# A change to a kernel

A Trainium2 kernel in raw Bass. Each change is traced through the code before it is run; then its result is given, and at the end why.

## The inputs

The reference program's inputs, by name, type and shape:

~~~text
x: float32 [16, 128, 128]
ctx_2048: float32 [16, 128, 256]
mask_S_fk1: float32 [128]
mask_S_fk0: float32 [128]
L0_xattn_Wq: float32 [128, 1024]
L0_xattn_Wk: float32 [256, 1024]
L0_xattn_Wv: float32 [256, 1024]
L0_xattn_Wo: float32 [1024, 128]
L0_xattn_bo: float32 [128]
L0_xattn_token_indices_A: int32 [2]
L0_xattn_token_indices_B: int32 [2]
L1_xattn_Wq: float32 [128, 1024]
L1_xattn_Wk: float32 [256, 1024]
L1_xattn_Wv: float32 [256, 1024]
L1_xattn_Wo: float32 [1024, 128]
L1_xattn_bo: float32 [128]
L1_xattn_token_indices_A: int32 [2]
L1_xattn_token_indices_B: int32 [2]
L2_xattn_wq: float32 [128, 128]
L2_xattn_wk: float32 [256, 32]
L2_xattn_wv: float32 [256, 32]
L2_xattn_wo: float32 [128, 128]
L2_xattn_norm_w: float32 [128]
L3_xattn_Wq: float32 [128, 1024]
L3_xattn_Wk: float32 [256, 1024]
L3_xattn_Wv: float32 [256, 1024]
L3_xattn_Wo: float32 [1024, 128]
L3_xattn_bo: float32 [128]
L3_xattn_token_indices_A: int32 [2]
L3_xattn_token_indices_B: int32 [2]
~~~

## The kernel

This version passes the check below. Parts that the changes do not touch are left out, as marked.

~~~python
from contextlib import ExitStack
import concourse.bass as bass
from concourse import mybir
F32 = mybir.dt.float32
F32R = mybir.dt.float32r
ALU = mybir.AluOpType
ACT = mybir.ActivationFunctionType
AX = mybir.AxisListType
P = 128
B, T, C = 16, 128, 128
CT, KT = 256, 2
HEADS, HD = 16, 64
INNER = HEADS * HD
PAIRS = HEADS // 2
KV, RD = 4, 8
REP = HEADS // KV
GB = 2
G = B // GB
GT = GB * T
SLOTS = 8
SUPPRESS = 20.0
EPS = 1e-5
FAR = 3.4e38
CHUNK = 3 * 256
WV0 = 4 * CHUNK
WCOLS = WV0 + KT * INNER
WIDE = 3
NARROW_AT = 2 * G
LAST_AT = 3 * G
def build_program(nc, x, ctx_in, masks, tokens, wq, wk, wv, wo, bo, nwq, nwk, nwv, nwo, nw, out):
    with ExitStack() as stack:
        def sb(name, shape, dt=F32):
            return stack.enter_context(nc.sbuf_tensor(name, shape, dt))
        def sem(name):
            return stack.enter_context(nc.semaphore(name))
# ... lines 36 to 45 left out
        v_sb = sb("v_sb", [P, GB, INNER])
# ... lines 47 to 53 left out
        mean_w = sb("mean_w", [P, 1])
        alpha = sb("alpha", [P, T], F32R)
        sel = sb("sel", [P, WIDE, T], F32R)
        bias = sb("bias", [P, WIDE, T])
        bo_sb = sb("bo_sb", [P, WIDE])
        nw_sb = sb("nw_sb", [P, 1])
        eps_sb = sb("eps_sb", [P, 1])
        nw_h, nw_l = sb("nw_h", [P, 8, P], F32R), sb("nw_l", [P, 8, P], F32R)
        nwo_h, nwo_l = sb("nwo_h", [P, REP, C], F32R), sb("nwo_l", [P, REP, C], F32R)
        sq = sb("sq", [P, B * T])
        last_x = sb("last_x", [P, GT])
        result_sb = sq
        root = sb("root", [P, B])
# ... lines 67 to 84 left out
        NK = KV * GT
        NK_AT = [0, 2 * GT * PAIRS - NK]
        nk_h, nk_l = ([k[:, at:at + NK].rearrange("p (g t) -> p g t", g=KV) for at in NK_AT]
                      for k in (k_hf, k_lf))
        nq_h, nq_l = ([q[:, e * REP * GT:(e + 1) * REP * GT].rearrange("p (r t) -> p r t", r=REP)
                       for e in range(2)] for q in (q_hf, q_lf))
        nv = [v_sb[:, e, 0:GB * P].rearrange("p (b n) -> p b n", b=GB) for e in range(2)]
        def bank(name):
            return stack.enter_context(nc.psum_tensor(name, [P, 512], F32))
        ps_s = [bank("ps_s0"), bank("ps_s1")]
        ps_t = bank("ps_t")
        ps_o = bank("ps_o")
        ps_k = bank("ps_k")
        ps_q = bank("ps_q")
        ps_v = bank("ps_v")
# ... lines 100 to 110 left out
        k_ready, k_hi, k_lo = sem("k_ready"), sem("k_hi"), sem("k_lo")
        q_ready, q_hi, q_lo = sem("q_ready"), sem("q_hi"), sem("q_lo")
        v_ready, v_copied = sem("v_ready"), sem("v_copied")
        nk_ready, nk_hi, nk_lo = sem("nk_ready"), sem("nk_hi"), sem("nk_lo")
        nq_ready, nq_hi, nq_lo = sem("nq_ready"), sem("nq_hi"), sem("nq_lo")
# ... lines 116 to 134 left out
        sq_ready, mean_ready, root_ready = sem("sq_ready"), sem("mean_ready"), sem("root_ready")
        inv_ready, peak_ready = sem("inv_ready"), sem("peak_ready")
        fin_t, fin_copied, stored = sem("fin_t"), sem("fin_copied"), sem("stored")
        def wait(eng, semaphore, value):
            if not isinstance(value, int) or value > 0:
                eng.wait_ge(semaphore, value)
        PIECES = {"wide": {0: [("k", 2, 0)], 1: [("v", 0, 0), ("q", 2, 0)], 2: [("k", 3, 0)],
                           3: [("v", 1, 0), ("q", 3, 0)], 4: [("k", 0, 1)], 5: [("v", 2, 0), ("q", 0, 1)],
                           6: [("k", 1, 1)], 7: [("q", 1, 1), ("v", 3, 0)]},
                  "narrow": {2: [("nv", 0, 0)], 4: [("nk", 0, 1)], 5: [("nq", 0, 1)], 7: [("nq", 1, 1)]}}
        FIRST_PIECES = [("k", 0), ("q", 0), ("k", 1), ("q", 1)]
        TLAG, PLAG, OLAG = 2, 3, 4
        XS_AT = 4
        UPDATE_AT = 5
        REFRESH = {0: 0, 3: 1, 5: 2, 6: 3, 7: 4}
        REFRESH_5 = 3
        REFRESH_WO = {1: 0, 3: 1, 5: 2, 7: 3}
        EARLY = 2 * (G - 2)
        MEAN_AT = 6
        def pieces(u, cur, nxt):
            found = []
            for kind, mine, ahead in (("wide", cur == "wide", nxt == "wide"),
                                      ("narrow", cur == "narrow", nxt == "narrow")):
                found += [p for p in PIECES[kind].get(u, ()) if (ahead if p[2] else mine)]
            return found
        def chunk(t, c):
            if c < 4:
                return t[:, c * CHUNK:(c + 1) * CHUNK]
            n = KT * INNER // 2
            return t[:, WV0 + (c - 4) * n:WV0 + (c - 3) * n]
        def o_bank(kind, step_of_slot, u):
            turns = kind == "narrow" and not (isinstance(step_of_slot, int) and step_of_slot == LAST_AT - 1)
            return ps_k if turns and u % 2 else ps_o
        def nk_bank(g):
            return ps_k if isinstance(g, int) and g == 0 else ps_v
        def raw(layer, c):
            if layer == 0 and c == 2:
                return probsT[:, :, :, :].rearrange("p r h t -> p (r h t)")[:, 0:CHUNK]
            turn = (c + (c > 2)) % 2 if layer == 0 else c % 2
            return w_raw[:, turn, 0:CHUNK if c < 4 else KT * INNER // 2]
        def raw_free(layer, c):
            if layer == 0:
                return {3: 1, 4: 2, 5: 4}.get(c, 0)
            return 6 * layer + max(c - 1, 0)
        def step_cols(g):
            return bass.ds(g * GT, GT)
        def walk(eng, step):
            w, n = "wide", "narrow"
            step(0, 0, 0, 0, None, w, w)
            with eng.Fori(1, G - 2) as s:
                step(s, s, s, 0, w, w, w)
            step(G - 2, G - 2, G - 2, 0, w, w, w)
            step(G - 1, G - 1, G - 1, 0, w, w, w)
            step(G, G, 0, 1, w, w, w)
            with eng.Fori(G + 1, 2 * G - 1) as s:
                step(s, s, s - G, 1, w, w, w)
            step(2 * G - 1, 2 * G - 1, G - 1, 1, w, w, n)
            step(NARROW_AT, 2 * G, 0, None, w, n, n)
            step(NARROW_AT + 1, 2 * G, 1, None, n, n, n)
            with eng.Fori(1, G // 2 - 1) as i:
                for e in range(2):
                    step(2 * i + (NARROW_AT + e), 2 * G, 2 * i + e, None, n, n, n, e)
            step(LAST_AT - 2, 2 * G, G - 2, None, n, n, n)
            step(LAST_AT - 1, 2 * G, G - 1, None, n, n, w)
            step(LAST_AT, 2 * G, 0, 2, n, w, w)
            with eng.Fori(1, G - 1) as g:
                step(g + LAST_AT, g + 2 * G, g, 2, w, w, w)
            step(4 * G - 1, 3 * G - 1, G - 1, 2, w, w, None)
        block = stack.enter_context(nc.Block())
        @block.sync
        def _(sp):
            def load_chunk(layer, c):
                wait(sp, w_hi, raw_free(layer, c))
                wait(sp, w_lo, raw_free(layer, c))
                dst = raw(layer, c)
                if c < 4:
                    cols = slice(256 * c, 256 * c + 256)
                    dst = dst.rearrange("p (m n) -> p m n", m=3)
                    sp.dma_start(dst[:, 0:KT, :],
                                 wk[layer].rearrange("(k p) n -> p k n", p=P)[:, :, cols]).then_inc(w_loaded[c], 16)
                    sp.dma_start(dst[:, KT, :], wq[layer, :, cols]).then_inc(w_loaded[c], 16)
                else:
                    sp.dma_start(dst.rearrange("p (k n) -> p k n", k=KT),
                                 wv[layer].rearrange("(k p) n -> p k n", p=P)[:, :, 512 * (c - 4):512 * (c - 3)])\
                      .then_inc(w_loaded[c], 16)
            def load_wo(layer, part):
                wait(sp, wo_hi, 4 * layer + part - 1)
                wait(sp, wo_lo, 4 * layer + part - 1)
                sp.dma_start(wo_raw[:, part % 2, :, :],
                             wo[layer, 256 * part:256 * part + 256].rearrange("(a p) n -> p a n", p=P))\
                  .then_inc(wo_loaded[part], 16)
            def load_cv(g, b, after):
                if after is not None:
                    wait(sp, after[0], after[1])
                for dst, src in ((cv_h, c_h), (cv_l, c_l)):
                    sp.dma_start(dst[:, b, :, :].bitcast(F32), src[:, :, bass.ds(g * GT + b * T, T)].bitcast(F32))\
                      .then_inc(cv_loaded[b], 16)
            def refresh(layer):
                s = G * layer + G - 1
                sp.wait_ge(q_ready, 4 * s + 1)
                sp.wait_ge(k_ready, 4 * s + 1)
                load_chunk(layer + 1, 0)
                for b in range(GB):
                    load_cv(G - 1, b, (v_ready, 4 * s - 1 + b))
                sp.wait_ge(q_ready, 4 * s + 2)
                sp.wait_ge(k_ready, 4 * s + 2)
                load_chunk(layer + 1, 1)
                sp.wait_ge(q_ready, 4 * s + 3)
                sp.wait_ge(k_ready, 4 * s + 3)
                load_chunk(layer + 1, 2)
                sp.wait_ge(q_ready, 4 * s + 4)
                sp.wait_ge(k_ready, 4 * s + 4)
                load_chunk(layer + 1, 3)
                sp.wait_ge(v_ready, 4 * s + 2)
                load_chunk(layer + 1, 4)
                load_cv(0, 0, (v_ready, 4 * s + 3))
                sp.wait_ge(y_ready, 4 * s + 1)
                load_wo(layer + 1, 0)
                load_cv(0, 1, (v_ready, 4 * s + 4))
                load_chunk(layer + 1, 5)
                for part in range(1, 4):
                    sp.wait_ge(y_ready, 4 * s + part + 1)
                    load_wo(layer + 1, part)
            for h in range(2):
                sp.dma_start(ctx_raw[h].rearrange("p (b c) -> p b c", c=CT),
                             ctx_in[8 * h:8 * h + 8].rearrange("b t c -> t b c")).then_inc(ctx_loaded[h], 16)
# ... lines 261 to 308 left out
            def store(g):
                wait(sp, fin_copied, g + 1)
                sp.dma_start(out[bass.ds(g * GB, GB)].rearrange("b t c -> t b c"),
                             result_sb[:, step_cols(g)].rearrange("p (b c) -> p b c", b=GB)).then_inc(stored, 16)
# ... lines 313 to 333 left out
            def clear(ap):
                cleared[0] += 1
                pool.memset(ap.bitcast(F32), 0.0).then_inc(k_cleared, 1)
                pool.wait_ge(k_cleared, cleared[0])
# ... lines 338 to 342 left out
            def norm(n, ring):
                wait(pool, rden_ready, n + 1)
                p = probs[:, ring, :, :]
                pool.tensor_tensor(p, p, rden[:, ring, :].unsqueeze(2).to_broadcast([P, 4, T]), ALU.mult)\
                    .then_inc(norm_done, 1)
            def squares(t, g):
                wait(pool, x_updated, t)
                xg = xT[:, step_cols(g)]
                pool.tensor_tensor(sq[:, step_cols(g)], xg, xg, ALU.mult).then_inc(sq_ready, 1)
            def clear_parity(t, e, after):
                wait(pool, scores_ready, 8 * t + after)
                for k in (k_hf, k_lf):
                    clear(k[:, NK_AT[e]:NK_AT[e] + NK])
# ... lines 356 to 378 left out
        def _(pe):
            def three(out_ap, lhs, rhs, first, last):
                (a_h, a_l), (b_h, b_l) = lhs, rhs
                pe.matmul(out_ap, a_h, b_l, start=first, stop=False, skip_group_check=True)
                pe.matmul(out_ap, a_l, b_h, start=False, stop=False, skip_group_check=True)
                return pe.matmul(out_ap, a_h, b_h, start=False, stop=last, skip_group_check=True)
# ... lines 385 to 407 left out
            def weights_wait(chunks):
                pe.wait_ge(w_hi, chunks)
                pe.wait_ge(w_lo, chunks)
# ... lines 411 to 430 left out
            def v_piece(t, s, i):
                b, half = i % 2, i // 2
                wait(pe, v_copied, 4 * s + i)
                wait(pe, cv_loaded[b], 32 * (t + 1))
                for k in range(KT):
                    at = WV0 + half * KT * 512 + k * 512
                    mm = three(ps_v[:, :], (cv_h[:, b, k, :], cv_l[:, b, k, :]),
                               (w_h[:, at:at + 512], w_l[:, at:at + 512]), k == 0, k == KT - 1)
                mm.then_inc(v_ready, 1)
            def nk_piece(g):
                wait(pe, nk_hi, g)
                wait(pe, nk_lo, g)
                dst = nk_bank(g)[:, 0:GT]
                for k in range(KT):
                    mm = three(dst, (nw_h[:, 4 + k, :], nw_l[:, 4 + k, :]),
                               (c_h[:, k, step_cols(g)], c_l[:, k, step_cols(g)]), k == 0, k == KT - 1)
                mm.then_inc(nk_ready, 1)
            def nq_piece(t, g, half):
                wait(pe, nq_hi, 2 * g + half)
                wait(pe, nq_lo, 2 * g + half)
                wait(pe, xs_hi, t + 1)
                wait(pe, xs_lo, t + 1)
                for i in range(2):
                    r = 2 * half + i
                    mm = three(ps_q[:, i * GT:(i + 1) * GT], (nw_h[:, r, :], nw_l[:, r, :]),
                               (xs_h[:, :], xs_l[:, :]), True, True)
                mm.then_inc(nq_ready, 1)
            def nv_piece(t, g):
                wait(pe, nv_copied, g)
                for b in range(GB):
                    wait(pe, cv_loaded[b], 32 * (t + 1))
                    for k in range(KT):
                        mm = three(ps_v[:, b * P:(b + 1) * P], (cv_h[:, b, k, :], cv_l[:, b, k, :]),
                                   (nw_h[:, 6 + k, :], nw_l[:, 6 + k, :]), k == 0, k == KT - 1)
                mm.then_inc(nv_ready, 1)
            def scores_wide(n, s, u):
                jj, b = u // 2, u % 2
# ... lines 468 to 471 left out
                for p in range(2):
                    pair, tok = 2 * jj + p, slice(b * T, (b + 1) * T)
                    mm = three(ps_s[u % 2][:, p * 2 * T:(p + 1) * 2 * T].rearrange("p (h t) -> p h t", h=2),
                               (q_h[:, pair, tok], q_l[:, pair, tok]),
                               (k_h[:, pair, :, tok], k_l[:, pair, :, tok]), True, True)
                mm.then_inc(scores_ready, 1)
            def scores_narrow(n, g, e, u):
                r, b = u // 2, u % 2
                wait(pe, exp_done, n - 1)
                if u == 0:
                    wait(pe, nk_hi, g + 1)
                    wait(pe, nk_lo, g + 1)
                if u in (0, 4):
                    wait(pe, nq_hi, 2 * g + u // 4 + 1)
                    wait(pe, nq_lo, 2 * g + u // 4 + 1)
                tok = slice(b * T, (b + 1) * T)
                three(ps_s[u % 2][:, :].rearrange("p (h t) -> p h t", h=4),
                      (nq_h[e][:, r, tok], nq_l[e][:, r, tok]),
                      (nk_h[e][:, :, tok], nk_l[e][:, :, tok]), True, True).then_inc(scores_ready, 1)
            def transposes(n, u):
                wait(pe, norm_done, n + 1)
                wait(pe, pt_copied, n)
                for h in range(4):
                    mm = pe.transpose(ps_t[:, h * T:(h + 1) * T], probs[:, u % 4, h, :], ident[:, :])
                mm.then_inc(pt_ready, 1)
            def weigh(n, t, u, kind, e, v_count):
                wait(pe, pt_copied, n + 1)
                bk = o_bank(kind, t, u)
                turns = kind == "narrow" and not (isinstance(t, int) and (t == LAST_AT - 1 or
                                                                          t == NARROW_AT and u == 0))
                wait(pe, o_hi, n - turns)
                wait(pe, o_lo, n - turns)
                if kind == "narrow" and isinstance(t, int) and t == NARROW_AT and u == 1:
                    pe.wait_ge(root_ready, 1)
                wait(pe, v_copied if kind == "wide" else nv_copied, v_count)
                jj, b = u // 2, u % 2
                for h in range(4):
                    if kind == "wide":
                        a, p = h % 2, h // 2
                        at = (4 * jj + h) * HD
                        mm = pe.matmul(bk[a * HD:(a + 1) * HD, p * T:(p + 1) * T], v_sb[:, b, at:at + HD],
                                       probsT[:, u % 2, h, :], start=True, stop=True)
                    else:
                        mm = pe.matmul(bk[32 * h:32 * h + 32, 0:T], nv[e][:, b, 32 * h:32 * h + 32],
                                       probsT[:, u % 2, h, :], start=True, stop=True)
                mm.then_inc(o_ready, 1)
            def y_piece(t, jj, kind, n_wo):
                wait(pe, o_hi, 8 * t + 2 * jj + 2)
                wait(pe, o_lo, 8 * t + 2 * jj + 2)
                if jj == 0:
                    wait(pe, x_updated, t)
                if kind == "wide":
                    pe.wait_ge(wo_hi, n_wo)
                    pe.wait_ge(wo_lo, n_wo)
                    for a in range(2):
                        mm = three(ps_y[:, 0:GT], (wo_h[:, 2 * jj + a, :], wo_l[:, 2 * jj + a, :]),
                                   (o_h[:, jj % 2, a, :], o_l[:, jj % 2, a, :]), jj + a == 0, jj + a == 4)
                else:
                    mm = three(ps_y[:, 0:GT], (nwo_h[:, jj, :], nwo_l[:, jj, :]),
                               (o_h[:, jj % 2, 0, :], o_l[:, jj % 2, 0, :]), jj == 0, jj == 3)
                mm.then_inc(y_ready, 1)
            def means(bk, first, last):
                pe.wait_ge(sq_ready, (last + 1) // GB)
                for b in range(first, last):
                    mm = pe.matmul(bk[:, b:b + 1], sq[:, b * T:(b + 1) * T], mean_w[:, :], start=True, stop=True)
                mm.then_inc(mean_ready, 1)
            def result(g):
                wait(pe, x_updated, g + (LAST_AT + 1))
                for b in range(GB):
                    mm = pe.transpose(ps_v[:, b * P:(b + 1) * P], last_x[:, b * T:(b + 1) * T], ident[:, :])
                mm.then_inc(fin_t, 1)
            def step(t, s, g, layer, prv, cur, nxt, e=None):
                first = isinstance(s, int) and isinstance(g, int) and g == 0
# ... lines 545 to 549 left out
                for u in range(SLOTS):
# ... lines 551 to 557 left out
                    for what, i, ahead in pieces(u, cur, nxt):
# ... lines 559 to 567 left out
                        elif what == "q":
# ... lines 569 to 572 left out
                            if cur == "narrow" and i == 0:
                                pe.wait_ge(nq_hi, 2 * G)
                                pe.wait_ge(nq_lo, 2 * G)
                            q_piece(t + ahead, s_next if ahead else s, i)
                        elif what == "v":
                            if first:
                                weights_wait(6 * layer + 5 + i // 2)
                            if i == 0 and prv == "narrow":
                                pe.wait_ge(nv_copied, G)
                            if i == 3 and layer == 2 and not first:
                                wait(pe, fin_copied, g)
                            v_piece(t, s, i)
                        elif what == "nk":
                            if cur == "wide":
                                pe.wait_ge(k_hi, 8 * G)
                                pe.wait_ge(k_lo, 8 * G)
                                pe.wait_ge(nw_hi, 2)
                                pe.wait_ge(nw_lo, 2)
                            else:
                                wait(pe, nv_copied, g + 1)
                            nk_piece(g_next)
                        elif what == "nq":
                            if cur == "wide" and i == 0:
                                pe.wait_ge(q_hi, 8 * G)
                                pe.wait_ge(q_lo, 8 * G)
                            nq_piece(t + 1, g_next, i)
                        elif what == "nv":
                            if first:
                                pe.wait_ge(v_copied, 8 * G)
                            elif not isinstance(t, int) or t > NARROW_AT + 1:
                                pe.wait_ge(root_ready, 2)
                            nv_piece(t, g)
                    if u == MEAN_AT and isinstance(t, int) and t == NARROW_AT - 1:
                        pe.wait_ge(nk_hi, 1)
                        pe.wait_ge(nk_lo, 1)
                        means(ps_k, 0, EARLY)
                    if u == MEAN_AT and isinstance(t, int) and t == NARROW_AT + 1:
                        pe.wait_ge(nk_hi, 3)
                        pe.wait_ge(nk_lo, 3)
                        means(ps_v, EARLY, B)
                    if u % 2 == 0 and (u == 6 or prv):
                        jj = (u // 2 + 1) % 4
                        if u == 6:
                            y_piece(t, 0, cur, None if layer is None else 4 * layer + 1 if first
                                    else 4 * layer + 4)
                        else:
                            y_piece(t - 1, jj, prv, 4 * (layer + 1) if layer is not None and not first
                                    else 4 * layer if layer is not None and prv == "wide" else 8)
                    if not (prv is None and u < PLAG):
# ... lines 622 to 624 left out
                            count = 4 * s + (2 * (m // 4) + m % 2 + 1 if m >= 0 else 0)
                        else:
                            count = g + 1 if m >= 0 else (G if cur == "wide" else g)
                        weigh(n - PLAG, t if m >= 0 else t - 1, m % 8, kind, e if m >= 0 else (1 if cur == "wide" else 1 - (e or 0)),
                              count)
                    if layer == 2 and u == UPDATE_AT + 1 and not first:
                        wait(pe, v_copied, 4 * s + 3)
                        result(g - 1)
            pe.wait_ge(setup_hi, 12)
            pe.wait_ge(setup_lo, 8)
            for what, i in FIRST_PIECES:
                weights_wait(i + 1)
                if what == "k":
                    k_piece(0, 0, i)
                else:
                    q_piece(0, 0, i)
            pe.wait_ge(k_cleared, 4)
            pe.wait_ge(bias_ready, 1)
            walk(pe, step)
            t = 4 * G
            for m in (2, 1):
                transposes(8 * t - m, 8 - m)
                if m == 2:
                    y_piece(t - 1, 1, "wide", 12)
                weigh(8 * t - m - 1, t - 1, 7 - m, "wide", None, 12 * G)
            weigh(8 * t - 1, t - 1, 7, "wide", None, 12 * G)
            y_piece(t - 1, 2, "wide", 12)
            y_piece(t - 1, 3, "wide", 12)
            pe.wait_ge(fin_copied, G - 1)
            result(G - 1)
        @block.scalar
        def _(act):
# ... lines 657 to 665 left out
            def split(layer, c):
                act.wait_ge(w_loaded[c], (32 if c < 4 else 16) * (layer + 1))
                act.activation(chunk(w_h, c), raw(layer, c), ACT.Copy).then_inc(w_hi, 1)
            def split_wo(layer, part):
                act.wait_ge(wo_loaded[part], 16 * (layer + 1))
                a = slice(2 * part, 2 * part + 2)
                act.activation(wo_h[:, a, :], wo_raw[:, part % 2, :, :], ACT.Copy).then_inc(wo_hi, 1)
            def split_narrow():
# ... lines 674 to 676 left out
                act.activation(nwo_h[:, :, :], nwo_raw, ACT.Copy).then_inc(nw_hi, 1)
            def split_x(g, kind, after, used):
                wait(act, x_updated, after)
                if used is not None:
                    wait(act, used[0], used[1])
                if kind == "wide":
                    act.activation(xs_h[:, :], xT[:, step_cols(g)], ACT.Copy).then_inc(xs_hi, 1)
                else:
                    act.activation(xs_h[:, :], xT[:, step_cols(g)], ACT.Identity, scale=nw_sb[:, 0:1])\
                       .then_inc(xs_hi, 1)
            def k_upper(s, jj):
                wait(act, k_ready, 4 * s + jj + 1)
                src = ps_k[:, :].rearrange("p (a t) -> p a t", a=2)
                for half in range(2):
                    rows = slice(64 * half, 64 * half + 64)
                    last = act.activation(k_h[rows, 2 * jj:2 * jj + 2, half, :], src[rows], ACT.Copy)
                last.then_inc(k_hi, 1)
            def q_upper(s, jj):
                wait(act, q_ready, 4 * s + jj + 1)
                act.activation(q_h[:, 2 * jj:2 * jj + 2, :], ps_q[:, :].rearrange("p (a t) -> p a t", a=2),
                               ACT.Copy, scale=-HD ** -0.5).then_inc(q_hi, 1)
            def v_copy(s, i):
                wait(act, v_ready, 4 * s + i + 1)
                act.activation(v_sb[:, i % 2, 512 * (i // 2):512 * (i // 2) + 512], ps_v[:, :], ACT.Copy)\
                   .then_inc(v_copied, 1)
            def nk_upper(g, e):
                wait(act, nk_ready, g + 1)
                for h in range(KV):
                    rows = slice(32 * h, 32 * h + 32)
                    last = act.activation(nk_h[e][rows, h, :], nk_bank(g)[rows, 0:GT], ACT.Copy)
                last.then_inc(nk_hi, 1)
            def nq_upper(g, e, half):
                wait(act, nq_ready, 2 * g + half + 1)
                act.activation(nq_h[e][:, 2 * half:2 * half + 2, :],
                               ps_q[:, :].rearrange("p (a t) -> p a t", a=2), ACT.Copy,
                               scale=RD ** -0.5).then_inc(nq_hi, 1)
            def nv_copy(g, e):
                wait(act, nv_ready, g + 1)
                act.activation(nv[e], ps_v[:, 0:GB * P].rearrange("p (b n) -> p b n", b=GB), ACT.Copy)\
                   .then_inc(nv_copied, 1)
            def roots(bk, first, last, count):
                act.wait_ge(mean_ready, count)
                act.activation(root[:, first:last], bk[:, first:last], ACT.Sqrt, bias=eps_sb[:, :])\
                   .then_inc(root_ready, 1)
            def result_copy(g):
                wait(act, fin_t, g + 1)
                act.activation(result_sb[:, step_cols(g)], ps_v[:, 0:GB * C], ACT.Copy).then_inc(fin_copied, 1)
            def exps(n, u, kind, e):
                wait(act, max_ready, n + 1)
                wait(act, pt_ready, n - 3)
                scale = -1.0 if kind == "wide" else inv[:, e, u % 2:u % 2 + 1]
                for h in range(4):
                    last = act.activation(probs[:, u % 4, h, :], ps_s[u % 2][:, h * T:(h + 1) * T], ACT.Exp,
                                          scale=scale, bias=nmax[:, u % 4, h:h + 1],
                                          accum_out=den[:, u % 4, h:h + 1])
                last.then_inc(exp_done, 1)
            def o_upper(t, n, m, kind):
                wait(act, o_ready, n + 1)
                wait(act, y_ready, 4 * t + m // 2 - 1)
                jj, b = m % 8 // 2, m % 2
                src = o_bank(kind, t if m >= 0 else t - 1, m % 8)
                if kind == "wide":
                    act.activation(o_h[:, jj % 2, :, b * T:(b + 1) * T],
                                   src[:, 0:2 * T].rearrange("p (a t) -> p a t", a=2), ACT.Copy)\
                       .then_inc(o_hi, 1)
                else:
                    act.activation(o_h[:, jj % 2, 0, b * T:(b + 1) * T], src[:, 0:T], ACT.Copy)\
                       .then_inc(o_hi, 1)
            def upper(s, s_next, g_next, e_next, g, e, found, clears):
                for what, i, ahead in found:
                    if what in clears and i == clears[what][0]:
                        act.wait_ge(k_cleared, clears[what][1])
                    if what == "k":
                        k_upper(s_next if ahead else s, i)
                    elif what == "q":
                        q_upper(s_next if ahead else s, i)
                    elif what == "v":
                        v_copy(s, i)
                    elif what == "nk":
                        nk_upper(g_next, e_next)
                    elif what == "nq":
                        nq_upper(g_next, e_next, i)
                    elif what == "nv":
                        nv_copy(g, e)
            def step(t, s, g, layer, prv, cur, nxt, e=None):
                last = isinstance(g, int) and g == G - 1
                known = isinstance(t, int)
                if e is None:
                    e = g % 2 if cur == "narrow" else 1
                s_next = s + (cur == "wide")
                g_next = 0 if last else g + 1
                e_next = 0 if cur == "wide" else 1 - e
                clears = {NARROW_AT - 1: {"nk": (0, 6)}, NARROW_AT: {"nk": (0, 8)}, LAST_AT - 1: {"k": (0, 10)},
                          LAST_AT: {"k": (3, 12)}}.get(t, {}) if known else {}
                for u in range(SLOTS):
                    n, m = 8 * t + u, u - OLAG
                    if not (prv is None and m < 0):
                        o_upper(t, n - OLAG, m, cur if m >= 0 else prv)
                    if layer == 2 and u == UPDATE_AT + 2 and not (known and g == 0):
                        result_copy(g - 1)
                    if u:
                        upper(s, s_next, g_next, e_next, g, e, pieces(u - 1, cur, nxt), clears)
                    elif prv:
                        upper(s - 1, s, g, e, g, e, pieces(7, prv, cur), {})
                    if known and t in (G - 1, NARROW_AT - 1) and u in REFRESH:
                        split(layer + 1, REFRESH[u])
                    if known and t == 0:
                        if u == 0:
                            for c in range(3, 5):
                                split(0, c)
                        if u == REFRESH_5:
                            split(0, 5)
                        if u in REFRESH_WO:
                            split_wo(0, REFRESH_WO[u])
                        if u == SLOTS - 1:
                            split_narrow()
                    if known and t in (G, NARROW_AT):
                        if u == REFRESH_5:
                            split(t // G, 5)
                        if u in REFRESH_WO:
                            split_wo(t // G, REFRESH_WO[u])
                    if u == XS_AT and nxt:
                        if cur == "wide":
                            used = (q_ready, 4 * s + 4)
                        else:
                            used = (nq_ready, 2 * g + 2)
                        split_x(g_next, nxt, 0 if layer == 0 and not last else t - 6, used)
                    if u == MEAN_AT + 1 and known and t == NARROW_AT - 1:
                        roots(ps_k, 0, EARLY, 1)
                    if u == MEAN_AT + 1 and known and t == NARROW_AT + 1:
                        roots(ps_v, EARLY, B, 2)
                    exps(n, u, cur, e)
            act.wait_ge(setup_hi, 12)
            for c in range(3):
                split(0, c)
                if c == 0:
                    split_x(0, "wide", 0, None)
                if c == 1:
                    for what, i in FIRST_PIECES:
                        (k_upper if what == "k" else q_upper)(0, i)
            walk(act, step)
            v_copy(3 * G - 1, 3)
            for m in range(OLAG, 0, -1):
                o_upper(4 * G, 32 * G - m, -m, "wide")
            result_copy(G - 1)
        @block.vector
        def _(dve):
            done = [0]
            def then(ins):
                done[0] += 1
                ins.then_inc(rows_step, 1)
                dve.wait_ge(rows_step, done[0])
# ... lines 829 to 861 left out
            def split(layer, c):
                dve.wait_ge(w_hi, 6 * layer + c + 1)
                dve.tensor_tensor(chunk(w_l, c), raw(layer, c), chunk(w_h, c).bitcast(F32),
                                  ALU.subtract).then_inc(w_lo, 1)
# ... lines 866 to 875 left out
            def split_x(t, g, kind):
                wait(dve, xs_hi, t + 1)
                if kind == "wide":
                    dve.tensor_tensor(xs_l[:, :], xT[:, step_cols(g)], xs_h[:, :].bitcast(F32), ALU.subtract)\
                       .then_inc(xs_lo, 1)
                else:
                    dve.scalar_tensor_tensor(out=xs_l[:, :], in0=xT[:, step_cols(g)], scalar=nw_sb[:, 0:1],
                                             in1=xs_h[:, :].bitcast(F32), op0=ALU.mult, op1=ALU.subtract)\
                       .then_inc(xs_lo, 1)
# ... lines 885 to 912 left out
            def update_x(t, g, layer):
                wait(dve, y_ready, 4 * t + 4)
                xg = xT[:, step_cols(g)]
                if layer is None:
                    dve.tensor_tensor(xg, ps_y[:, 0:GT], xg, ALU.add).then_inc(x_updated, 1)
                else:
                    dve.scalar_tensor_tensor(out=xg if layer < 2 else last_x[:, :], in0=ps_y[:, 0:GT],
                                             scalar=bo_sb[:, layer:layer + 1], in1=xg, op0=ALU.add,
                                             op1=ALU.add).then_inc(x_updated, 1)
# ... lines 922 to 929 left out
            def maxima(n, u):
                wait(dve, scores_ready, n + 1)
                dve.tensor_reduce(peak[:, u % 4, :], ps_s[u % 2][:, :].rearrange("p (h t) -> p h t", h=4),
                                  AX.X, ALU.max, negate=True).then_inc(peak_ready, 1)
            def scale_maxima(g, u, e):
                wait(dve, peak_ready, 8 * g + u + 1)
                dve.tensor_scalar(nmax[:, u % 4, :], peak[:, u % 4, :], inv[:, e, u % 2:u % 2 + 1], None,
                                  ALU.mult).then_inc(max_ready, 1)
            def sums(n, u):
                wait(dve, exp_done, n + 1)
                dve.reciprocal(rden[:, u % 4, :], den[:, u % 4, :]).then_inc(rden_ready, 1)
            def pt_copy(n, u):
                wait(dve, pt_ready, n + 1)
                wait(dve, o_ready, n - 1)
                dve.tensor_copy(probsT[:, u % 2, :, :], ps_t[:, :].rearrange("p (h t) -> p h t", h=4))\
                   .then_inc(pt_copied, 1)
            def o_lower(t, n, m, kind):
                wait(dve, o_hi, n + 1)
                jj, b = m % 8 // 2, m % 2
                src = o_bank(kind, t if m >= 0 else t - 1, m % 8)
                tok = slice(b * T, (b + 1) * T)
                if kind == "wide":
                    dve.tensor_tensor(o_l[:, jj % 2, :, tok], src[:, 0:2 * T].rearrange("p (a t) -> p a t", a=2),
                                      o_h[:, jj % 2, :, tok].bitcast(F32), ALU.subtract).then_inc(o_lo, 1)
                else:
                    dve.tensor_tensor(o_l[:, jj % 2, 0, tok], src[:, 0:T],
                                      o_h[:, jj % 2, 0, tok].bitcast(F32), ALU.subtract).then_inc(o_lo, 1)
# ... lines 957 to 966 left out
            def step(t, s, g, layer, prv, cur, nxt, e=None):
                first = isinstance(g, int) and g == 0
                last = isinstance(g, int) and g == G - 1
                known = isinstance(t, int)
                if e is None:
                    e = g % 2 if cur == "narrow" else 1
                s_next = s + (cur == "wide")
                g_next = 0 if last else g + 1
                e_next = 0 if cur == "wide" else 1 - e
                for u in range(SLOTS):
                    n = 8 * t + u
                    if cur == "wide":
                        if not (prv is None and u < 1):
                            sums(n - 1, (u - 1) % 8)
                        minima(n, u, layer)
                    else:
                        if u == 0:
                            dve.wait_ge(root_ready, 2 if not known or g >= EARLY // GB else 1)
                            dve.reciprocal(inv[:, e, :], root[:, bass.ds(g * GB, GB)]).then_inc(inv_ready, 1)
                        maxima(n, u)
                        sums(n - 1, (u - 1) % 8)
                        if u == 0:
                            wait(dve, inv_ready, g + 1)
                        scale_maxima(g, u, e)
                    m = u - OLAG
                    if not (prv is None and m < 0):
                        o_lower(t, n - OLAG, m, cur if m >= 0 else prv)
                    if not (prv is None and u < TLAG):
                        pt_copy(n - TLAG, (u - TLAG) % 8)
                    if u == UPDATE_AT and prv:
                        update_x(t - 1, G - 1 if first else g - 1,
                                 (layer if not first else layer - 1) if layer is not None and prv == "wide"
                                 else 1 if prv == "wide" else None)
                    if u:
                        lower(s, s_next, g_next, e_next, pieces(u - 1, cur, nxt))
                    elif prv:
                        lower(s - 1, s, g, e, pieces(7, prv, cur))
                    if known and t in (G - 1, NARROW_AT - 1) and u in REFRESH:
                        split(layer + 1, REFRESH[u])
                    if known and t == 0:
                        if u == 0:
                            for c in range(3, 5):
                                split(0, c)
                        if u == REFRESH_5:
                            split(0, 5)
                        if u in REFRESH_WO:
                            split_wo(0, REFRESH_WO[u])
                        if u == SLOTS - 1:
                            split_narrow()
                    if known and t in (G, NARROW_AT):
                        if u == REFRESH_5:
                            split(t // G, 5)
                        if u in REFRESH_WO:
                            split_wo(t // G, REFRESH_WO[u])
                    if u == XS_AT and nxt:
                        split_x(t + 1, g_next, nxt)
# ... lines 1023 to 1029 left out
                if c == 1:
                    for what, i in FIRST_PIECES:
                        (k_lower if what == "k" else q_lower)(0, i)
            dve.wait_ge(columns_loaded, 16 * 2)
            walk(dve, step)
            sums(32 * G - 1, 7)
            o_lower(4 * G, 32 * G - 4, -4, "wide")
            pt_copy(32 * G - 2, 6)
            o_lower(4 * G, 32 * G - 3, -3, "wide")
            pt_copy(32 * G - 1, 7)
            for m in (-2, -1):
                o_lower(4 * G, 32 * G + m, m, "wide")
            update_x(4 * G - 1, G - 1, 2)
def kernel(**inputs):
    import numpy as _np
    import concourse.bacc as _bacc
    from concourse import mybir as _mybir
    from concourse.bass_utils import run_bass_kernel_spmd as _run
    a = {k: _np.asarray(v) for k, v in inputs.items()}
    wide = ("L0", "L1", "L3")
    def stacked(name):
        return _np.stack([a[f"{w}_xattn_{name}"] for w in wide])
    arrays = {
        "x": a["x"], "ctx_in": a["ctx_2048"], "masks": _np.stack([a["mask_S_fk1"], a["mask_S_fk0"]]),
        "tokens": _np.stack([stacked("token_indices_A"), stacked("token_indices_B")], axis=1),
        "wq": stacked("Wq"), "wk": stacked("Wk"), "wv": stacked("Wv"), "wo": stacked("Wo"), "bo": stacked("bo").T,
        "nwq": a["L2_xattn_wq"], "nwk": a["L2_xattn_wk"], "nwv": a["L2_xattn_wv"], "nwo": a["L2_xattn_wo"],
        "nw": a["L2_xattn_norm_w"][:, None],
    }
    arrays = {f"in_{k}": _np.ascontiguousarray(v) for k, v in arrays.items()}
    nc = _bacc.Bacc("TRN2", target_bir_lowering=False, num_devices=1)
    args = [nc.dram_tensor(k, v.shape, _mybir.dt.from_np(v.dtype), kind="ExternalInput").ap()
            for k, v in arrays.items()]
    args.append(nc.dram_tensor("out_x", (B, T, C), _mybir.dt.float32, kind="ExternalOutput").ap())
    build_program(nc, *args)
    r = _run(nc, [arrays], core_ids=[0])
    return r.results[0]["out_x"]
~~~

## The check

Each version is built for the chip and then run in the instruction-level simulator with its race detector on. The run must end, and the outputs must be finite and agree with the reference within bounds. A version can fail by a data race, a semaphore race, a deadlock, NaN or inf, wrong values, a read of memory that it has not written, or a refusal by the build. The simulator fills memory that was never written with NaN and refuses most reads of bytes that still belong to an earlier tile. The race detector takes semaphore waits and drains, with what follows from them, as order. Queue order serves between TensorE's matmuls and transposes, except in the row-tile case below; on another engine it does not order a compute instruction's write after an earlier compute instruction's read, whatever the distance. It also counts as data races, when nothing orders them, two engines on one PSUM bank and 32-partition quadrant, reads included; two matmuls from different row tiles of one tiling mode into one bank and quadrant; and two Pool instructions in which different Q7 cores both read or both write the same 16 partitions, the cores being counted from each operand's start partition. A wait on an engine's compute instruction covers its earlier compute instructions. Most reads of SBUF or PSUM bytes last written under another tensor's name are refused, padding included.

## Change 1, to the kernel above

~~~diff
--- before.py
+++ after.py
@@ -88,7 +88,7 @@
                       for k in (k_hf, k_lf))
         nq_h, nq_l = ([q[:, e * REP * GT:(e + 1) * REP * GT].rearrange("p (r t) -> p r t", r=REP)
                        for e in range(2)] for q in (q_hf, q_lf))
-        nv = [v_sb[:, e, 0:GB * P].rearrange("p (b n) -> p b n", b=GB) for e in range(2)]
+        nv = [v_sb[:, e, INNER // 2:INNER // 2 + GB * P].rearrange("p (b n) -> p b n", b=GB) for e in range(2)]
         def bank(name):
             return stack.enter_context(nc.psum_tensor(name, [P, 512], F32))
         ps_s = [bank("ps_s0"), bank("ps_s1")]
@@ -138,19 +138,19 @@
         def wait(eng, semaphore, value):
             if not isinstance(value, int) or value > 0:
                 eng.wait_ge(semaphore, value)
-        PIECES = {"wide": {0: [("k", 2, 0)], 1: [("v", 0, 0), ("q", 2, 0)], 2: [("k", 3, 0)],
-                           3: [("v", 1, 0), ("q", 3, 0)], 4: [("k", 0, 1)], 5: [("v", 2, 0), ("q", 0, 1)],
-                           6: [("k", 1, 1)], 7: [("q", 1, 1), ("v", 3, 0)]},
-                  "narrow": {2: [("nv", 0, 0)], 4: [("nk", 0, 1)], 5: [("nq", 0, 1)], 7: [("nq", 1, 1)]}}
+        PIECES = {"wide": {0: [("v", 0, 0), ("q", 2, 0)], 1: [("k", 2, 0)], 2: [("v", 1, 0), ("q", 3, 0)],
+                           3: [("k", 3, 0)], 4: [("v", 2, 0), ("q", 0, 1)], 5: [("k", 0, 1)],
+                           6: [("v", 3, 0), ("q", 1, 1)], 7: [("k", 1, 1)]},
+                  "narrow": {2: [("nv", 0, 0)], 5: [("nk", 0, 1), ("nq", 0, 1)], 7: [("nq", 1, 1)]}}
         FIRST_PIECES = [("k", 0), ("q", 0), ("k", 1), ("q", 1)]
-        TLAG, PLAG, OLAG = 2, 3, 4
-        XS_AT = 4
-        UPDATE_AT = 5
+        TLAG, PLAG, OLAG = 3, 4, 5
+        XS_AT = 3
+        UPDATE_AT = 6
         REFRESH = {0: 0, 3: 1, 5: 2, 6: 3, 7: 4}
-        REFRESH_5 = 3
-        REFRESH_WO = {1: 0, 3: 1, 5: 2, 7: 3}
+        REFRESH_5 = 2
+        REFRESH_WO = {2: 0, 4: 1, 6: 2, 7: 3}
         EARLY = 2 * (G - 2)
-        MEAN_AT = 6
+        MEAN_AT = 4
         def pieces(u, cur, nxt):
             found = []
             for kind, mine, ahead in (("wide", cur == "wide", nxt == "wide"),
@@ -197,7 +197,8 @@
             step(LAST_AT - 2, 2 * G, G - 2, None, n, n, n)
             step(LAST_AT - 1, 2 * G, G - 1, None, n, n, w)
             step(LAST_AT, 2 * G, 0, 2, n, w, w)
-            with eng.Fori(1, G - 1) as g:
+            step(LAST_AT + 1, 2 * G + 1, 1, 2, w, w, w)
+            with eng.Fori(2, G - 1) as g:
                 step(g + LAST_AT, g + 2 * G, g, 2, w, w, w)
             step(4 * G - 1, 3 * G - 1, G - 1, 2, w, w, None)
         block = stack.enter_context(nc.Block())
@@ -231,27 +232,21 @@
                       .then_inc(cv_loaded[b], 16)
             def refresh(layer):
                 s = G * layer + G - 1
-                sp.wait_ge(q_ready, 4 * s + 1)
-                sp.wait_ge(k_ready, 4 * s + 1)
-                load_chunk(layer + 1, 0)
-                for b in range(GB):
-                    load_cv(G - 1, b, (v_ready, 4 * s - 1 + b))
-                sp.wait_ge(q_ready, 4 * s + 2)
-                sp.wait_ge(k_ready, 4 * s + 2)
-                load_chunk(layer + 1, 1)
-                sp.wait_ge(q_ready, 4 * s + 3)
-                sp.wait_ge(k_ready, 4 * s + 3)
-                load_chunk(layer + 1, 2)
-                sp.wait_ge(q_ready, 4 * s + 4)
-                sp.wait_ge(k_ready, 4 * s + 4)
-                load_chunk(layer + 1, 3)
-                sp.wait_ge(v_ready, 4 * s + 2)
+                def chunk_of_pairs(c):
+                    sp.wait_ge(q_ready, 4 * s + c + 1)
+                    sp.wait_ge(k_ready, 4 * s + c + 1)
+                    load_chunk(layer + 1, c)
+                load_cv(G - 1, 0, (v_ready, 4 * s - 1))
+                chunk_of_pairs(0)
+                load_cv(G - 1, 1, (v_ready, 4 * s))
+                for c in range(1, 4):
+                    chunk_of_pairs(c)
+                load_cv(0, 0, (v_ready, 4 * s + 3))
                 load_chunk(layer + 1, 4)
-                load_cv(0, 0, (v_ready, 4 * s + 3))
+                load_cv(0, 1, (v_ready, 4 * s + 4))
+                load_chunk(layer + 1, 5)
                 sp.wait_ge(y_ready, 4 * s + 1)
                 load_wo(layer + 1, 0)
-                load_cv(0, 1, (v_ready, 4 * s + 4))
-                load_chunk(layer + 1, 5)
                 for part in range(1, 4):
                     sp.wait_ge(y_ready, 4 * s + part + 1)
                     load_wo(layer + 1, part)
@@ -501,8 +496,6 @@
                                                                           t == NARROW_AT and u == 0))
                 wait(pe, o_hi, n - turns)
                 wait(pe, o_lo, n - turns)
-                if kind == "narrow" and isinstance(t, int) and t == NARROW_AT and u == 1:
-                    pe.wait_ge(root_ready, 1)
                 wait(pe, v_copied if kind == "wide" else nv_copied, v_count)
                 jj, b = u // 2, u % 2
                 for h in range(4):
@@ -530,10 +523,10 @@
                     mm = three(ps_y[:, 0:GT], (nwo_h[:, jj, :], nwo_l[:, jj, :]),
                                (o_h[:, jj % 2, 0, :], o_l[:, jj % 2, 0, :]), jj == 0, jj == 3)
                 mm.then_inc(y_ready, 1)
-            def means(bk, first, last):
+            def means(first, last):
                 pe.wait_ge(sq_ready, (last + 1) // GB)
                 for b in range(first, last):
-                    mm = pe.matmul(bk[:, b:b + 1], sq[:, b * T:(b + 1) * T], mean_w[:, :], start=True, stop=True)
+                    mm = pe.matmul(ps_q[:, b:b + 1], sq[:, b * T:(b + 1) * T], mean_w[:, :], start=True, stop=True)
                 mm.then_inc(mean_ready, 1)
             def result(g):
                 wait(pe, x_updated, g + (LAST_AT + 1))
@@ -579,8 +572,8 @@
                                 weights_wait(6 * layer + 5 + i // 2)
                             if i == 0 and prv == "narrow":
                                 pe.wait_ge(nv_copied, G)
-                            if i == 3 and layer == 2 and not first:
-                                wait(pe, fin_copied, g)
+                            if i == 0 and layer == 2 and not (isinstance(g, int) and g < 2):
+                                wait(pe, fin_copied, g - 1)
                             v_piece(t, s, i)
                         elif what == "nk":
                             if cur == "wide":
@@ -592,27 +585,24 @@
                                 wait(pe, nv_copied, g + 1)
                             nk_piece(g_next)
                         elif what == "nq":
-                            if cur == "wide" and i == 0:
-                                pe.wait_ge(q_hi, 8 * G)
-                                pe.wait_ge(q_lo, 8 * G)
+                            if i == 0 and isinstance(t, int) and t in (NARROW_AT - 1, NARROW_AT + 1):
+                                pe.wait_ge(root_ready, 1 if t < NARROW_AT else 2)
                             nq_piece(t + 1, g_next, i)
                         elif what == "nv":
                             if first:
                                 pe.wait_ge(v_copied, 8 * G)
-                            elif not isinstance(t, int) or t > NARROW_AT + 1:
-                                pe.wait_ge(root_ready, 2)
                             nv_piece(t, g)
                     if u == MEAN_AT and isinstance(t, int) and t == NARROW_AT - 1:
-                        pe.wait_ge(nk_hi, 1)
-                        pe.wait_ge(nk_lo, 1)
-                        means(ps_k, 0, EARLY)
+                        pe.wait_ge(q_hi, 8 * G)
+                        pe.wait_ge(q_lo, 8 * G)
+                        means(0, EARLY)
                     if u == MEAN_AT and isinstance(t, int) and t == NARROW_AT + 1:
-                        pe.wait_ge(nk_hi, 3)
-                        pe.wait_ge(nk_lo, 3)
-                        means(ps_v, EARLY, B)
-                    if u % 2 == 0 and (u == 6 or prv):
+                        pe.wait_ge(nq_hi, 4)
+                        pe.wait_ge(nq_lo, 4)
+                        means(EARLY, B)
+                    if u % 2 and (u == 7 or prv):
                         jj = (u // 2 + 1) % 4
-                        if u == 6:
+                        if u == 7:
                             y_piece(t, 0, cur, None if layer is None else 4 * layer + 1 if first
                                     else 4 * layer + 4)
                         else:
@@ -628,7 +618,7 @@
                         weigh(n - PLAG, t if m >= 0 else t - 1, m % 8, kind, e if m >= 0 else (1 if cur == "wide" else 1 - (e or 0)),
                               count)
                     if layer == 2 and u == UPDATE_AT + 1 and not first:
-                        wait(pe, v_copied, 4 * s + 3)
+                        wait(pe, v_copied, 4 * s + 4)
                         result(g - 1)
             pe.wait_ge(setup_hi, 12)
             pe.wait_ge(setup_lo, 8)
@@ -642,12 +632,12 @@
             pe.wait_ge(bias_ready, 1)
             walk(pe, step)
             t = 4 * G
-            for m in (2, 1):
-                transposes(8 * t - m, 8 - m)
-                if m == 2:
+            for u in range(PLAG):
+                if u < TLAG:
+                    transposes(8 * t + u - TLAG, u + 8 - TLAG)
+                if u == 1:
                     y_piece(t - 1, 1, "wide", 12)
-                weigh(8 * t - m - 1, t - 1, 7 - m, "wide", None, 12 * G)
-            weigh(8 * t - 1, t - 1, 7, "wide", None, 12 * G)
+                weigh(8 * t + u - PLAG, t - 1, u + 8 - PLAG, "wide", None, 12 * G)
             y_piece(t - 1, 2, "wide", 12)
             y_piece(t - 1, 3, "wide", 12)
             pe.wait_ge(fin_copied, G - 1)
@@ -714,9 +704,9 @@
                 wait(act, nv_ready, g + 1)
                 act.activation(nv[e], ps_v[:, 0:GB * P].rearrange("p (b n) -> p b n", b=GB), ACT.Copy)\
                    .then_inc(nv_copied, 1)
-            def roots(bk, first, last, count):
+            def roots(first, last, count):
                 act.wait_ge(mean_ready, count)
-                act.activation(root[:, first:last], bk[:, first:last], ACT.Sqrt, bias=eps_sb[:, :])\
+                act.activation(root[:, first:last], ps_q[:, first:last], ACT.Sqrt, bias=eps_sb[:, :])\
                    .then_inc(root_ready, 1)
             def result_copy(g):
                 wait(act, fin_t, g + 1)
@@ -772,8 +762,8 @@
                     n, m = 8 * t + u, u - OLAG
                     if not (prv is None and m < 0):
                         o_upper(t, n - OLAG, m, cur if m >= 0 else prv)
-                    if layer == 2 and u == UPDATE_AT + 2 and not (known and g == 0):
-                        result_copy(g - 1)
+                    if layer == 2 and u == 0 and not (known and g < 2):
+                        result_copy(g - 2)
                     if u:
                         upper(s, s_next, g_next, e_next, g, e, pieces(u - 1, cur, nxt), clears)
                     elif prv:
@@ -802,9 +792,9 @@
                             used = (nq_ready, 2 * g + 2)
                         split_x(g_next, nxt, 0 if layer == 0 and not last else t - 6, used)
                     if u == MEAN_AT + 1 and known and t == NARROW_AT - 1:
-                        roots(ps_k, 0, EARLY, 1)
+                        roots(0, EARLY, 1)
                     if u == MEAN_AT + 1 and known and t == NARROW_AT + 1:
-                        roots(ps_v, EARLY, B, 2)
+                        roots(EARLY, B, 2)
                     exps(n, u, cur, e)
             act.wait_ge(setup_hi, 12)
             for c in range(3):
@@ -815,7 +805,7 @@
                     for what, i in FIRST_PIECES:
                         (k_upper if what == "k" else q_upper)(0, i)
             walk(act, step)
-            v_copy(3 * G - 1, 3)
+            result_copy(G - 2)
             for m in range(OLAG, 0, -1):
                 o_upper(4 * G, 32 * G - m, -m, "wide")
             result_copy(G - 1)
@@ -984,10 +974,10 @@
                             dve.wait_ge(root_ready, 2 if not known or g >= EARLY // GB else 1)
                             dve.reciprocal(inv[:, e, :], root[:, bass.ds(g * GB, GB)]).then_inc(inv_ready, 1)
                         maxima(n, u)
-                        sums(n - 1, (u - 1) % 8)
                         if u == 0:
                             wait(dve, inv_ready, g + 1)
                         scale_maxima(g, u, e)
+                        sums(n - 1, (u - 1) % 8)
                     m = u - OLAG
                     if not (prv is None and m < 0):
                         o_lower(t, n - OLAG, m, cur if m >= 0 else prv)
@@ -1033,12 +1023,10 @@
             dve.wait_ge(columns_loaded, 16 * 2)
             walk(dve, step)
             sums(32 * G - 1, 7)
-            o_lower(4 * G, 32 * G - 4, -4, "wide")
-            pt_copy(32 * G - 2, 6)
-            o_lower(4 * G, 32 * G - 3, -3, "wide")
-            pt_copy(32 * G - 1, 7)
-            for m in (-2, -1):
+            for m in range(-OLAG, 0):
                 o_lower(4 * G, 32 * G + m, m, "wide")
+                if m < TLAG - OLAG + 1:
+                    pt_copy(32 * G + m + (OLAG - TLAG), m + (OLAG - TLAG) + 8)
             update_x(4 * G - 1, G - 1, 2)
 def kernel(**inputs):
     import numpy as _np
~~~

### Trace

1. The hunks, in the diff's order.
   - `nv` moves to columns 512:768 of each half of `v_sb`.
   - `PIECES` is reordered: v and q on even slots, k on odd slots, and narrow nk with nq at 5. TLAG, PLAG, OLAG become 3, 4, 5; XS_AT 3, UPDATE_AT 6, REFRESH_5 2, REFRESH_WO shifted, MEAN_AT 4.
   - `walk` peels step g=1 of layer 2.
   - `refresh` on the SP queue is reordered.
   - `weigh` loses a wait on `root_ready`.
   - `means` and `roots` move from `ps_k`/`ps_v` to `ps_q`, and the waits around nq and nv change with them.
   - y pieces move to odd slots. The `fin_copied` wait moves to v(0), and `result` waits for `v_copied` 4s+4.
   - The PE tail becomes a loop over PLAG slots.
   - On ACT, `result_copy(g - 2)` runs at u=0; after the walk `result_copy(G - 2)` replaces `v_copy`.
   - On DVE, `sums` follows `scale_maxima`, and the tail becomes a loop over m.

2. `nv` against the wide values. Does `nv_copy(0, 0)` overwrite v_sb[:, 0, 512:768] while a wide `weigh` still reads it? The reader is slot 4 (jj=2, b=0, columns 512:767), issued at NARROW_AT u=0. `nv_piece` is issued at u=2, and `nv_copy` waits `nv_ready`, a wait that covers the earlier matmuls. On return, v(3) rewrites half 1, columns 512: at LAST_AT u=6, after the last narrow weighs at u=0..3. No overlap remains.

3. Wide v timing. v(0..3) issue at u=0, 2, 4, 6. Slots 0 and 2 are weighed at u=4 and 6, slots 4 and 6 at the next step's u=0 and 2, so v(2) at u=4 follows both. For m=4, `4 * s + (2 * (m // 4) + m % 2 + 1` asks 4s+3, which v(2) supplies one step earlier. The counts fit.

4. Means in `ps_q`. At t=15, u=4, q(2) and q(3) were issued at u=0 and 2. `pe.wait_ge(q_hi, 8 * G)` and the q_lo wait cover both readers of the bank. EARLY is 12, so `sq_ready` must be 6: groups 0 to 5, the last updated at step 14, u=6. The Pool lines that place `squares` are left out. `roots` runs on ACT at u=5, and `nq_piece` at u=5 waits `root_ready` 1. ACT needs only weighs and scores from PE u=4 and earlier, plus its own u=5 scores after the root, so there is no cycle. At t=17 the waits are `nq_hi` 4, `nq_lo` 4 and then `root_ready` 2. Those waits make the removed root waits on `ps_k` and `ps_v` unnecessary.

5. `ps_k` at the return to wide. Narrow slots 5 and 7 of LAST_AT-2 use `ps_k` at LAST_AT-1 u=1 and 3. Is k(0) at u=5 behind their evacuation? The weigh at u=4 has t == LAST_AT-1, so `turns` is false and it waits o_hi and o_lo for everything earlier. That matmul precedes k(0) on PE, so the bank is free.

6. q(0) now comes before k(0), at u=4. Does q wait for the new layer's chunk 0? The opening lines of the q branch are left out, so this stays unknown. `split_x` at u=3 waits `q_ready` 4s+4, met by q(3) at u=2.

7. `refresh`, s = 7. `load_cv(G-1, 0)` needs v_ready 27 (step 6, u=4); chunk 0 needs q 29 (u=4) and k 29 (u=5); `load_cv(G-1, 1)` needs v_ready 28 (u=6); chunk 1 needs q (u=6) and k (u=7). Chunks 2 and 3 follow q and k of step 7, u=0 to 3. Chunk 4 now sits behind v_ready 31, later than v(1), its last reader. Each wait is met by an earlier PE issue, and `raw_free` by splits at u=0, 3, 5, 6.

8. Results. `result(g-1)` issues at u=7 after `v_copied` 4s+4, which ACT gives at u=7 in `upper`. v(0) of step g waits `fin_copied` g-1, given by `result_copy(g-2)` at u=0, whose transpose was issued at step g-1 u=7. After the walk, copies 6 and 7 remain; PE waits `fin_copied` 7 before `result(7)`. v(3) is already copied at u=7, so the removed `v_copy` is not missed.

9. PE tail, t=32: u=0, 1, 2 give `transposes` 253, 254, 255; u=0..3 give `weigh` 252 to 255. The walk issues `transposes(n - TLAG)`, by the same lag that DVE prints. Indices 0 to 255 make 256 increments of `pt_ready`, one for each of 32·8 slots.

10. DVE tail. The walk's last slot, n=255, does `pt_copy(252)`, leaving 253, 254, 255. The loop is `for m in range(-OLAG, 0)`, m = -5 to -1, with `if m < TLAG - OLAG + 1:`, that is m < -1. It calls `pt_copy(32 * G + m + (OLAG - TLAG), ...)`, where OLAG - TLAG = 2:
    - m=-5: pt_copy(253)
    - m=-4: pt_copy(254)
    - m=-3: pt_copy(255)
    - m=-2: the test -2 < -1 holds, so pt_copy(256, 8).

    Is the fourth call harmless? `wait(dve, pt_ready, n + 1)` there asks for 257. `pt_ready` is incremented only by `transposes`, and slot 256 does not exist, so it stops at 256. DVE blocks for good.

11. What hangs with it. `o_lower` for m=-1 comes after that wait, so `o_lo` stays at 255. `y_piece(t - 1, 3)` waits `o_lo` 8·31+8 = 256 and never issues. `update_x(31)` is never reached, so `result(7)`, `result_copy(7)` and the last store wait too. The old tail made exactly two copies for TLAG 2; the new one makes four for TLAG 3, so the mismatch belongs to the loop's bound and not to a hidden line.

12. The moved `sums`. `scale_maxima(n)` writes nmax ring n%4, whose reader exp n-4 is behind the `exp_done` wait of `sums(n-2)` in the slot before. It holds.

13. Weighing. The wait for `pt_ready` 257 is met on every schedule, at the end of the run, and nothing can raise the semaphore. One earlier doubt is q's weights wait, on unseen lines, and it is only possible. The forecast is a hang in the DVE tail.

Verdict before the run: it deadlocks (chance of passing: 3 in 100).

### Result

The version deadlocked.

~~~text
DeadlockException: Deadlock detected!
simulate(): machine quiescent with 6 timeline(s) still parked — deadlock:
  The program has branches, so an instruction said to be still to come may never run.
  Core 0: DVE is stuck at I-11113 (EventSemaphore, just before kernel.py:934): pt_ready (Sem105) is 256 and must be >= 257. Everything found on this core that adds to it has run; PE I-6420 (Matmult, kernel.py:490) is the last in program order.
  Core 0: ACT is stuck at I-8545 (Activation, kernel.py:713): fin_t (Sem169) is 7 and must be >= 8. PE I-6460 (Matmult, kernel.py:534) would add 1, but comes 9 instructions after I-6450, where PE is stuck.
  Core 0: PL is stuck at I-11133 (EventSemaphore): barrier_Pool_Activation_PE_DVE_SP_gather (Sem96) is 0 and must be >= 4. SP I-11130 (Drain, just after kernel.py:306) would add 1, but comes 2 instructions after I-401, where SP is stuck; 3 more instructions would add to it.
  Core 0: PE is stuck at I-6450 (EventSemaphore, just before kernel.py:377): o_lo (Sem109) is 255 and must be >= 256. DVE I-11116 (TensorTensor, kernel.py:942) would add 1, but comes 2 instructions after I-11113, where DVE is stuck.
  Core 0: SP is stuck at I-401 (DMACopy, kernel.py:306): fin_copied (Sem170) is 7 and must be >= 8. ACT I-8545 (Activation, kernel.py:713) would add 1, but ACT is stuck at it.
~~~

## Trying a fix

Step 10 found it: DVE waits for `pt_ready` 257 against 256, from the fourth `pt_copy` at m=-2. PE's `o_lo` 255 follows as in step 11. The bound must give exactly TLAG copies, so `m < TLAG - OLAG` replaces it, leaving 253, 254 and 255.

~~~diff
--- before.py
+++ after.py
@@ -1026,5 +1026,5 @@
             for m in range(-OLAG, 0):
                 o_lower(4 * G, 32 * G + m, m, "wide")
-                if m < TLAG - OLAG + 1:
+                if m < TLAG - OLAG:
                     pt_copy(32 * G + m + (OLAG - TLAG), m + (OLAG - TLAG) + 8)
             update_x(4 * G - 1, G - 1, 2)
~~~

With -2 as the bound, m = -5, -4, -3 copy slots 253 to 255, and the last two passes run `o_lower` alone. `pt_copy(255)` needs `o_ready` 254, from `weigh(253)`, whose `o_lo` 253 comes from m=-4, so the tail has no cycle. `o_lo` then reaches 256, and `y_piece`, `update_x` and `result(7)` follow. The remaining risk is a race or wrong value in this final stretch, or one reported only once the run ends. Chance of passing: 90 in 100.

The patched version passed the check.

The pass confirms the bound: the tail makes three copies, `o_lower` for m = -1 runs, and the last result is stored. The patch cures the fault. It only drops a call for a slot that does not exist, so no part of the change and no overlap is given up. The other hunks are tested only together, and the patched version was not run on a chip. The check shows no other printed place that needs mending.

## Why change 1 failed

The rule comes from the code: a drain must make as many calls as its lag leaves over, since no instruction supplies an increment for a slot past the last. Before the change, the two copies were written out by hand to match `TLAG` 2, with no bound to miscount. A chip would hang too (not run); the same semaphore counts hold there.

The trace in hindsight. The forecast was right. Step 10 decided it, and step 11 gave the chain as the message prints it. Step 3 has one false line: "For `m=4`" the count asks 4s+3. The call is `weigh(n - PLAG, ..., m % 8, ...)`, so with `PLAG` 4 m likely runs from -4 to 3, its own line being left out. Slot 4 is weighed at the next step's u=0 as m = -4, where the count is `4 * s` of that step, all of the earlier steps' v pieces. Step 4's "ACT needs only weighs and scores" leaves out some waits: before `roots` at t=15, u=5, ACT also waits for `y_ready` in `o_upper`, for `v_ready` of v(2), and for the load of chunk 2 that it splits. The PE work behind these is issued at u=4 or earlier, so the step's conclusion stands. The patched version's pass settles, in the simulator, step 6's doubt about q's weights and step 4's about `squares`, both on left-out lines. Step 9's count in the walk also rests on a left-out line, and the message's 256 bears it out.

To carry over. When a pipeline lag changes or its drain is rewritten, list the drain's calls by hand. The drained indices must run from the walk's last one plus one to the final slot, and each consumer's wait must not exceed the producer's total.
